# A change to a kernel

A Trainium2 kernel in raw Bass for eight cores. Each change is traced through the code before it is run; then its result is given, and at the end why.

## The inputs

From the reference program:

~~~python
kernel_name = 'mk_sandwich_d1_jaxref_2048_fb4429'
def setup_inputs(seed: int = 0):
    np.random.seed(seed)
    _w = jnp.asarray
    def _L0_attn_setup():
        import jax, jax.numpy as jnp
        import numpy as np
        DIM = 2048
        HEADS = 32
        WINDOW = 8
        B = 4
        N = 197
        def _local_mask(w, n):
            i = jnp.arange(n)[:, None]
            j = jnp.arange(n)[None, :]
            d = jnp.abs(i - j).astype(jnp.float32)
            in_win = (j >= i - w) & (j < i + w)
            return jnp.where(in_win, (w - d / 2.0) / w, 0.0)
        key = jax.random.key(seed)
        k1, k2, k3, k4 = jax.random.split(key, 4)
        x = jax.random.normal(k1, (B, N, DIM), dtype=jnp.float32)
        qkv_w = jax.random.normal(k2, (3 * DIM, DIM), dtype=jnp.float32) * 0.02
        proj_w = jax.random.normal(k3, (DIM, DIM), dtype=jnp.float32) * 0.02
        proj_b = jax.random.normal(k4, (DIM,), dtype=jnp.float32) * 0.02
        return {'x': x, 'qkv_w': qkv_w, 'proj_w': proj_w, 'proj_b': proj_b}
    _L0_attn_in = _L0_attn_setup()
    def _L0_ffn_setup():
        import jax, jax.numpy as jnp
        import numpy as np
        D_IN = 2048
        D_OUT = 2048
        EPS = 1e-05
        key = jax.random.key(seed)
        k_x, k_w = jax.random.split(key)
        x = jax.random.normal(k_x, (8, 2048, D_IN), dtype=jnp.float32)
        weight = jax.random.normal(k_w, (D_OUT, D_IN), dtype=jnp.float32)
        gamma = jnp.ones((D_OUT,), dtype=jnp.float32)
        beta = jnp.zeros((D_OUT,), dtype=jnp.float32)
        ln_weight = jnp.ones((D_IN,), dtype=jnp.float32)
        ln_bias = jnp.zeros((D_IN,), dtype=jnp.float32)
        return {'x': x, 'weight': weight, 'gamma': gamma, 'beta': beta, 'ln_weight': ln_weight, 'ln_bias': ln_bias}
    _L0_ffn_in = _L0_ffn_setup()
    _d = {
        "L0_attn_x": _L0_attn_in["x"],
        "L0_attn_qkv_w": _L0_attn_in["qkv_w"],
        "L0_attn_proj_w": _L0_attn_in["proj_w"],
        "L0_attn_proj_b": _L0_attn_in["proj_b"],
        "L0_ffn_weight": _L0_ffn_in["weight"],
        "L0_ffn_gamma": _L0_ffn_in["gamma"],
        "L0_ffn_beta": _L0_ffn_in["beta"],
        "L0_ffn_ln_weight": _L0_ffn_in["ln_weight"],
        "L0_ffn_ln_bias": _L0_ffn_in["ln_bias"],
    }
    _x0 = _d["L0_attn_x"]
    _d["L0_attn_x"] = jax.random.normal(jax.random.fold_in(jax.random.key(seed), 1), (1, 8192, 2048), dtype=_x0.dtype)
    del _x0
    return _d
~~~

## The kernel

This version passes the check below. Parts that the changes do not touch are left out, as marked.

~~~python
import numpy as np
import ml_dtypes
import concourse.bass as bass
import concourse.mybir as mybir
from concourse.bass_utils import run_bass_kernel_spmd
F32 = mybir.dt.float32
BF16 = mybir.dt.bfloat16
FP8 = mybir.dt.float8e4
U8 = mybir.dt.uint8
AF = mybir.ActivationFunctionType
ALU = mybir.AluOpType
AX = mybir.AxisListType
D = 2048
HD = 64
NCORES = 8
OWN = 1024
HALO = 8
NT = 8
TOK = OWN + 2 * HALO
KWIN = 144
KG = 347
WRAP = 32
BAND = WRAP + 16
SW = NT * BAND
PAIRS = 32
NEG = -1.0e30
EPS = 1e-5
SEQ = 8192
NB = 512
HALFW = 8 * NB
FULLW = 16 * NB
VROW = 8 * 128
V_ITEMS = ([(0, vt) for vt in range(8)] + [(0, 8)] + [(1, vt) for vt in range(8)]
           + [(2, vt) for vt in range(8)] + [(2, 8)] + [(3, vt) for vt in range(8)])
STEPS = 64
ACT_APPLIES = (0, 5, 7)
LEAD = 1
FFN0 = 1 + NT - LEAD
SLOTS = FFN0 + NT
NBANK = 8
HS = 1024
ATT_STRIPS = 27
class Count:
    def __init__(self, nc, name):
        self.sem = nc.alloc_semaphore(name)
        self.n = 0
    def on(self, inst):
        self.n += 1
        inst.then_inc(self.sem, 1)
        return self.n
def build_program():
    nc = bass.Bass("TRN2", target_bir_lowering=False)
    x_hbm = nc.dram_tensor("x_shard", [OWN + 2 * HALO, D], F32, kind="ExternalInput").ap()
    qk_strips = nc.dram_tensor("qk_strips", [32, 128, 16, 128], F32, kind="ExternalInput").ap()
    v_w = nc.dram_tensor("v_w", [4, 4, 128, 4 * NB], F32, kind="ExternalInput").ap()
    proj_wt = nc.dram_tensor("proj_wt", [4, 4, 128, 4 * NB], F32, kind="ExternalInput").ap()
    ffn_wt = nc.dram_tensor("ffn_wt", [D, D], F32, kind="ExternalInput").ap()
    bias_bc = nc.dram_tensor("bias_bc", [3, 128, D], F32, kind="ExternalInput").ap()
    lnwb_bc = nc.dram_tensor("lnwb_bc", [2, 128, D], BF16, kind="ExternalInput").ap()
    masks = nc.dram_tensor("masks", [128, SW], BF16, kind="ExternalInput").ap()
    wrap_in = nc.dram_tensor("wrap_bias", [128, NT * WRAP], BF16, kind="ExternalInput").ap()
    ident_in = nc.dram_tensor("ident", [128, 128], BF16, kind="ExternalInput").ap()
    y_hbm = nc.dram_tensor("y_scratch", [OWN, D], F32, kind="Internal").ap()
    sc_scr = nc.dram_tensor("sc_scr", [1], F32, kind="Internal").ap()
    out_hbm = nc.dram_tensor("out", [OWN, D], F32, kind="ExternalOutput").ap()
    def sem(name):
        return nc.alloc_semaphore(name)
    base = (nc.sbuf_base + 63) // 64 * 64
    at_small = base
# ... lines 70 to 76 left out
    nc.alloc_sbuf_tensor("arena", [128, at_f + size_f - nc.sbuf_base], U8)
    def place(name, cols, dtype, at, rows=128):
        return nc.alloc_sbuf_tensor_at(name, [rows, cols], dtype, offset=at)
    ident = place("identb", 128, BF16, at_small)
# ... lines 81 to 84 left out
    soft = place("soft", 48, F32, at_small + 2176)
    scalev = place("scalev", 1, F32, at_small + 2368)
    colmax = place("colmax", 1, F32, at_small + 2400)
    srow = place("srow", 1, F32, at_small + 2432, rows=1)
    epsv = place("epsv", 1, F32, at_small + 2464)
    eps2 = place("eps2", 1, F32, at_small + 2496)
    attnT = place("attnT", 16 * OWN, BF16, at_attn)
    vwbf = place("vwbf", 2 * FULLW, BF16, at_attn)
    projb = place("projb", D, F32, at_lnp)
    warm = place("warm", 1, F32, at_small + 2592)
    fin = place("fin", 16, F32, at_small + 2528)
    Wp = place("Wp", 4 * FULLW, BF16, at_wp)
    xbuf = place("xbuf", 3 * D, F32, at_wp)
    xbuf3 = place("xbuf3", D, F32, at_f)
    xbuf4 = place("xbuf4", D, F32, at_f + 40960)
    xhalo = place("xhalo", D, F32, at_f + 51840, rows=2 * HALO)
    lnbf = place("lnbf", 2 * D, BF16, at_wp + 24576)
    lnT = place("lnT", 16 * TOK, BF16, at_lnT)
    VTOK = place("VTOK", 16 * VROW, BF16, at_v)
    Wf = place("Wf", 16 * VROW * 2, FP8, at_v)
    fwstage = place("fwstage", 2 * HS, F32, at_f)
    wbf = place("wbf", 4 * D, BF16, at_f + 8192)
    VB = place("VB", 3 * NT * 128, BF16, at_f + 24576)
    wstrip = place("wstrip", 3 * 8 * WRAP, F32, at_f + 30720)
    pn = place("pn", 2 * 8 * WRAP, BF16, at_f + 33792)
    VH = place("VH", D, BF16, at_f + 36352, rows=2 * HALO)
# ... lines 111 to 113 left out
    QT = place("QT", 2 * OWN, BF16, at_f + 51840)
# ... lines 115 to 120 left out
    junk = place("junk", D, BF16, at_f + 65536)
# ... lines 122 to 125 left out
    gam = place("gam", D, F32, at_wp)
    bet = place("bet", D, F32, at_wp + 8192)
# ... lines 128 to 130 left out
    xnT4 = attnT[:].rearrange("p (m c s) -> p m s c", c=128, s=4)
# ... lines 132 to 135 left out
    banks = [nc.alloc_psum_tensor(f"bank{i}", [128, NB], F32) for i in range(8)]
# ... lines 137 to 161 left out
    def xs(u):
        slot = (u - 1) % 5
        if u == 0:
            return xhalo[:]
        return xbuf[:, slot * D:(slot + 1) * D] if slot < 3 else (xbuf3 if slot == 3 else xbuf4)[:]
    def x_rows(u):
        return 2 * HALO if u == 0 else 128
    def x_applied(u):
        count = len([i for i in range(u + 1) if (i in ACT_APPLIES) == (u in ACT_APPLIES)])
        return (applied_s if u in ACT_APPLIES else applied_v), count
    def ls(u):
        return lnbf[:, u % 2 * D:(u % 2 + 1) * D]
    def mvc(u, i, n=1):
        return mv[:, 4 * u + i:4 * u + i + n]
    def x_evac(u, half):
        src = tpx[half].rearrange("p (k c) -> p k c", c=128)
        parts = [(0, 0, 8), (8, 8 + OWN, 8)] if u == 0 else [(0, 8 + 128 * (u - 1), 128)]
        return [(lnT3[:, half * 8:(half + 1) * 8, do:do + wd], src[:, :, so:so + wd]) for so, do, wd in parts]
    def v_evac(n):
        ng, vt = V_ITEMS[n]
        return (VTOK4[:, 4 * ng:4 * ng + 4, vt, :], vbanks[n % 4][:].rearrange("p (h c) -> p h c", c=128))
    def v_by_dve(n):
        return V_ITEMS[n][1] == 8 or n % 2 == 0
    def v_evacuated(n):
        count = len([i for i in range(n + 1) if v_by_dve(i) == v_by_dve(n)])
        return (v_evv if v_by_dve(n) else v_evs), count
# ... lines 188 to 199 left out
    centred = sem("centred")
# ... lines 201 to 209 left out
    def step(g):
        return 0 <= g < STEPS
    def wslot(n):
        return wbf[:, (n % 4) * D:(n % 4 + 1) * D]
    def qt(ph):
        return QT[:, (ph % 2) * OWN:(ph % 2 + 1) * OWN]
    def ktz(ph):
        return KTz[:, (ph % 2) * 2 * TOK:(ph % 2 + 1) * 2 * TOK].rearrange("p (h c) -> p h c", c=TOK)
    def ts4(H):
        return (tstrip[:, (H % 3) * 8 * BAND:(H % 3 + 1) * 8 * BAND]
                .rearrange("p (i h c) -> p i h c", h=2, c=BAND))
    def ws(H):
        return wstrip[:, (H % 3) * 8 * WRAP:(H % 3 + 1) * 8 * WRAP]
    def ws3(H):
        return ws(H).rearrange("p (u c) -> p u c", c=WRAP)
    def ws4(H):
        return ws(H).rearrange("p (i h c) -> p i h c", h=2, c=WRAP)
    def pns(H):
        return pn[:, (H % 2) * 8 * WRAP:(H % 2 + 1) * 8 * WRAP]
    def dm(H):
        return Dm[:, (H % 2) * 32 * WRAP:(H % 2 + 1) * 32 * WRAP]
    def four(ap, H, n):
        b = 4 * (H % 2)
        return ap[:, b * n:(b + 4) * n].rearrange("p (i c) -> p i c", c=n)[:, :, None, :].broadcast_to([128, 4, 2, n])
    def neg_max(H):
        return soft[:, (H % 2) * 24:(H % 2) * 24 + 8]
    def total(H):
        return soft[:, (H % 2) * 24 + 8:(H % 2) * 24 + 16]
    def rtotal(H):
        return soft[:, (H % 2) * 24 + 16:(H % 2) * 24 + 24]
    def each(ap):
        return ap[:, :, None].broadcast_to([128, 8, WRAP])
    def done_groups(G, half):
        return [n for n in range(5 * STEPS // 4) if step(G) and (16 * n + 15) // 10 == 2 * G + half]
    def o_out(H):
        return (attnT4[:, 4 * (H % 2):4 * (H % 2) + 4, H // 2, :],
                obanks[H % 2][:].rearrange("p (i c) -> p i c", c=128))
    def fw_strip(i):
        return ffn_wt[(i // 2) * 128:(i // 2 + 1) * 128, (i % 2) * HS:(i % 2 + 1) * HS]
    def fw_slot(i):
        return fwstage[:, (i % 2) * HS:(i % 2 + 1) * HS]
    def fw_sign(i):
        return Wf[:, (i // 2) * 2 * VROW + (i % 2) * HS:(i // 2) * 2 * VROW + (i % 2 + 1) * HS]
    lead = [("p", t_, ng) for t_, ng in ((0, 0), (0, 1), (1, 0), (1, 1), (2, 0), (2, 1), (0, 2), (1, 2), (2, 2), (0, 3))]
    rest = [("p", t_, ng) for t_ in range(LEAD, NT) for ng in range(4) if ("p", t_, ng) not in lead]
    ffn = [("f", t_, ng) for t_ in range(NT) for ng in range(4)]
    order = lead + rest + ffn
    gidx = {g: i for i, g in enumerate(order)}
# ... lines 258 to 262 left out
    bank_mm = sem("t_bank_mm")
    evacd = sem("t_evacd")
# ... lines 265 to 283 left out
    y_in = [sem("t_y_in0"), sem("t_y_in1")]
    f_made = sem("t_f_made")
    last_made = sem("t_last_made")
    last_sq = sem("t_last_sq")
    last_y = sem("t_last_y")
    last_mean = sem("t_last_mean")
    last_centred = sem("t_last_centred")
    last_out = sem("t_last_out")
    f_sq = sem("t_f_sq")
    f_bias = sem("t_f_bias")
    f_normed = sem("t_f_normed")
    out_made = sem("t_out_made")
    gam_scaled = sem("t_gam_scaled")
    out_done = [sem(f"t_out_done{i}") for i in range(3)]
    v_own = Count(nc, "v_own")
    g_own = Count(nc, "g_own")
    s_own = Count(nc, "s_own")
    def sc(t_, i, n=1):
        return tst[:, t_ * 16 + i:t_ * 16 + i + n]
    def at(t_):
        return abuf[:, (t_ % 3) * D:(t_ % 3 + 1) * D]
    def xb(t_):
        return xnb[:, (t_ % 2) * D:(t_ % 2 + 1) * D]
    def xt(t_):
        return xnblk[:, (t_ % 2) * D:(t_ % 2 + 1) * D]
    def word_blocks(j, a, b):
        return (attnT4[32 * b:32 * b + 32, j].rearrange("p k c -> p (k c)")
                .rearrange("p (m c) -> p m c", c=512)[:, :, 128 * a:128 * a + 128],
                xt(j)[32 * a:32 * a + 32, 512 * b:512 * b + 512].rearrange("p (m c) -> p m c", c=128))
    def ft(t_):
        return fbuf[:, (t_ % 3) * D:(t_ % 3 + 1) * D]
    def yt(t_):
        return ybuf[:, (t_ % 2) * D:(t_ % 2 + 1) * D]
    def bank(i):
        return mbanks[i % NBANK][:]
    def block(ap, ng):
        return ap[:, ng * NB:(ng + 1) * NB]
    def tail_strips(s):
        return range(31, 32) if s == 1 else range(0)
    lead_strips = {6: (27, 28), 8: (29, 30)}
    def job(j):
        return 0 <= j < NT
    with nc.Block() as blk:
        @blk.sync
        def _(q):
# ... lines 329 to 336 left out
            def load_f(i):
                if i >= 2:
                    q.wait_ge(signed, i - 1)
                    q.wait_ge(amaxed, i - 1)
                q.dma_start(out=fw_slot(i), in_=fw_strip(i)).then_inc(fw_in[i % 2], 16)
            def shift_v(ph):
                if ph >= 3:
                    q.wait_ge(o_mm, 2 * (ph - 2))
                done, to = vb_in[ph % 3], VB4[:, ph % 3]
                for a in range(4):
                    q.dma_start(out=to[32 * a + 16:32 * a + 32], in_=VTOK4[32 * a + 16:32 * a + 32, ph]).then_inc(done, 16)
                for a in range(3):
                    q.dma_start(out=to[32 * a:32 * a + 16], in_=VTOK4[32 * a + 32:32 * a + 48, ph]).then_inc(done, 16)
                q.dma_start(out=to[96:112, 0:7, :], in_=VTOK4[0:16, ph, 1:8, :]).then_inc(done, 16)
                q.dma_start(out=to[96:112, 7, :], in_=VH3[:, ph, :]).then_inc(done, 16)
            load_f(0)
# ... lines 353 to 364 left out
            def turn(j):
                q.wait_ge(xn_blk, j + 1)
                for a in range(2):
                    for b in range(4):
                        to, of = word_blocks(j, a, b)
                        q.dma_start(out=to, in_=of).then_inc(xn_low[j], 16)
            def load_y(t_):
                q.wait_ge(y_out, 16 * (t_ + 1))
                if t_ >= 2:
                    q.wait_ge(out_made, t_ - 1)
                q.dma_start(out=yt(t_), in_=y_hbm[128 * t_:128 * t_ + 128, :]).then_inc(y_in[t_ % 2], 16)
# ... lines 376 to 401 left out
            def load_x(u):
                if u >= 6:
                    g_.wait_ge(*x_applied(u - 5))
                g_.dma_start(out=xs(u), in_=x_hbm[HALO + 128 * (u - 1):HALO + 128 * u, :]).then_inc(x_in[u], 16)
            def load_quarter(i):
                c0 = i * 4 * NB
                g_.dma_start(out=vwbf[:, c0:c0 + 4 * NB], in_=v_w[0, i]).then_inc(vq_in[i], 16)
            def load_v(ng):
                g_.dma_start(out=vwbf[:, (ng % 2) * FULLW:(ng % 2 + 1) * FULLW].rearrange("p (q c) -> p q c", q=4),
                             in_=v_w[ng].rearrange("q p c -> p q c")).then_inc(vw_in[ng - 1], 16)
            def load_strip(n):
                if n >= 4:
                    g_.wait_ge(group_mm, 5 * (n // 2 - 1))
                g_.dma_start(out=wslot(n), in_=qk_strips[n // 2 + 16 * (n % 2)].rearrange("p k c -> p (k c)")
                             ).then_inc(qk_in[n % 4], 16)
            def load_proj(ng):
                g_.dma_start(out=Wp[:, ng * FULLW:(ng + 1) * FULLW].rearrange("p (q c) -> p q c", q=4),
                             in_=proj_wt[ng].rearrange("q p c -> p q c")).then_inc(wp_in[ng], 16)
            def wrap(H):
                g_.wait_ge(masked, H + 1)
                first = g_own.on(g_.tensor_add(ws4(H), ts4(H)[:, :, :, 0:WRAP], four(wrapb, H, WRAP)))
                g_.wait_ge(g_own.sem, first)
                g_.tensor_add(ws4(H)[:, :, :, 0:16], ws4(H)[:, :, :, 0:16], ts4(H)[:, :, :, WRAP:BAND]).then_inc(wrapped, 1)
# ... lines 425 to 449 left out
            def centre(H):
                g_.wait_ge(maxed, H + 1)
                g_.tensor_add(ws3(H), ws3(H), each(neg_max(H))).then_inc(centred, 1)
            def norm(H):
                g_.wait_ge(recip, H + 1)
                if H >= 2:
                    g_.wait_ge(turned, H - 1)
                g_.tensor_mul(pns(H).rearrange("p (u c) -> p u c", c=WRAP), ws3(H), each(rtotal(H))).then_inc(normed, 1)
# ... lines 458 to 480 left out
            def xn_high_blocks(c):
                g_.wait_ge(xn_blk, c + 1)
                for a in range(2, 4):
                    for b in range(4):
                        to, of = word_blocks(c, a, b)
                        g_.dma_start(out=to, in_=of).then_inc(xn_high[c], 16)
            def store_y(j):
                g_.dma_start(out=y_hbm[128 * j:128 * j + 128, :], in_=at(j)).then_inc(y_out, 16)
# ... lines 489 to 512 left out
        def _(t):
            def x_transposes(u):
                t.wait_ge(*x_applied(u))
                rows = x_rows(u)
                for half in range(2):
                    if u:
                        t.wait_ge(tx_v if half == 0 else tx_s, u)
                    for k8 in range(8):
                        kc = half * 8 + k8
                        last = t.transpose(tpx[half][:, k8 * 128:k8 * 128 + rows],
                                           ls(u)[0:rows, kc * 128:(kc + 1) * 128], ident[0:rows, 0:rows])
                    last.then_inc(half_tx, 1)
            def v_bank_free(n):
                if n >= 4:
                    t.wait_ge(*v_evacuated(n - 4))
            def v_part(n, i):
                v_tile(n, 4 * i, 4 * i + 4)
# ... lines 530 to 581 left out
            def scores(H):
# ... lines 583 to 589 left out
                for i in range(4):
                    for a in range(4):
                        c0 = 128 * (b0 + i) + 32 * a
                        last = t.matmul(sbanks[H % 2][32 * a:32 * a + 32, 2 * BAND * i:2 * BAND * (i + 1)],
                                        qt(ph)[:, c0:c0 + 32], ktz(ph)[:, :, c0:c0 + BAND], start=True, stop=True)
                last.then_inc(score_mm, 1)
            def values(H):
                ph = H // 2
# ... lines 598 to 604 left out
                for i in range(4):
                    b = 4 * (H % 2) + i
                    for half, rows in ((0, VTOK4[:, ph, b, :]), (1, VB4[:, ph % 3, b, :])):
                        for h in range(2):
                            last = t.matmul(out[64 * h:64 * h + 64, i, :, 16 * half:16 * half + 16],
                                            rows[:, 64 * h:64 * h + 64],
                                            probs[:, :, 2 * i + h, 16 * half:16 * half + 16], start=True, stop=True)
                last.then_inc(o_mm, 1)
            def tail_mm(i, k0, k1):
                stage, t_, ng = order[i]
                for kc in range(k0, k1):
                    if i < 5 and kc in (0, 14, 15):
                        t.wait_ge(o_ev, 2 * max(kc + 1, 14))
                    if kc == 0:
                        if stage == "p" and t_ < 3:
                            t.wait_ge(wp_in[ng], 16)
                        if i >= NBANK:
                            t.wait_ge(evacd, i - NBANK + 1)
                        elif i == 1 or i == 3:
                            t.wait_ge(k_ev, 45 + k_through[i + 1])
                        elif i == 2:
                            t.wait_ge(q_ev, 32)
                        elif i == 7:
                            t.wait_ge(o_ev, PAIRS)
                        elif i == 4 or i == 5:
                            t.wait_ge(masked, PAIRS + i - 5)
                        elif i == 6:
                            t.wait_ge(o_ev, PAIRS - 1)
                    rhs = (Wp[:, (ng * 16 + kc) * NB:(ng * 16 + kc + 1) * NB] if stage == "p"
                           else Wf[:, kc * 2 * VROW + ng * NB:kc * 2 * VROW + (ng + 1) * NB])
                    lhs = attnT4[:, t_, kc, :] if stage == "p" else xnT4[:, 4 * t_ + kc // 4, kc % 4, :]
                    last = t.matmul(bank(i), lhs, rhs,
                                    start=(kc == 0), stop=(kc == 15))
                if k1 == 16:
                    last.then_inc(bank_mm, 1)
            t.wait_ge(ident_in_sem, 16)
            x_transposes(0)
            x_transposes(1)
            x_transposes(2)
            v_part(0, 0)
            x_transposes(3)
            v_part(1, 0)
            v_part(0, 1)
            v_part(1, 1)
            v_part(2, 0)
# ... lines 650 to 696 left out
            def fill(n0, n1):
                for i, kc in early[n0:n1]:
                    tail_mm(i, kc, kc + 1)
# ... lines 700 to 712 left out
                tail_mm(i, 0, 16)
            for s_ in range(1, SLOTS):
                stage, t_ = ("p", s_ - 1 + LEAD) if s_ < FFN0 else ("f", s_ - FFN0)
                if s_ == FFN0:
                    t.wait_ge(signed, 32)
                if stage == "f":
                    t.wait_ge(xn_low[t_], 128)
                    t.wait_ge(xn_high[t_], 128)
                for ng in range(4):
                    if gidx[(stage, t_, ng)] >= len(lead):
                        tail_mm(gidx[(stage, t_, ng)], 0, 16)
        @blk.scalar
        def _(s):
            def x_copy(u):
                s.wait_ge(half_tx, 2 * u + 2)
                for dst, src in x_evac(u, 1):
                    last = s.copy(dst, src)
                last.then_inc(tx_s, 1)
            def v_copy(n):
                s.wait_ge(tile_mm, n + 1)
                if V_ITEMS[n][1] == 8:
                    if n > 8:
                        s.wait_ge(*v_evacuated(8))
                    for i in range(2):
                        s.copy(vhal[32 * i:32 * i + 2 * HALO, :],
                               vbanks[n % 4][64 + 32 * i:64 + 32 * i + 2 * HALO, :]).then_inc(v_half, 1)
                    return
                dst, src = v_evac(n)
                s.copy(dst, src).then_inc(v_evs, 1)
            def qk_copy(gg):
                ph, gi = divmod(gg, 5)
                is_k, c0, wd = groups[gi]
                s.wait_ge(group_mm, gg + 1)
                if ph >= 2:
                    s.wait_ge(score_mm, 2 * (ph - 1))
                if is_k:
                    s.copy(ktz(ph)[0:64, 0, c0:c0 + wd], qkbanks[gg % 3][0:64, 0:wd])
                    s.copy(ktz(ph)[64:128, 1, c0:c0 + wd], qkbanks[gg % 3][64:128, 0:wd]).then_inc(k_ev, 1)
                else:
                    s.copy(qt(ph)[:, c0 - 8:c0 - 8 + wd], qkbanks[gg % 3][:, 0:wd]).then_inc(q_ev, 1)
            def sign(i):
                if i < ATT_STRIPS:
                    s.wait_ge(o_mm, 2 * (i // 2 + 1))
                s.wait_ge(fw_in[i % 2], 16 * (i // 2 + 1))
                s.activation(fw_sign(i), fw_slot(i), AF.Sign, saturate=False).then_inc(signed, 1)
            def rstd(dst, src, n, ready, eps, scale=1.0):
                s.wait_ge(ready, n)
                s.wait_ge(s_own.sem, s_own.on(s.activation(dst, src, AF.Ln, bias=eps[:], scale=scale)))
                return s.activation(dst, dst, AF.Exp, scale=-0.5)
            def x_rstd(u):
                rstd(mvc(u, 2), mvc(u, 1), u + 1, var_ready, epsv).then_inc(rstd_ready, 1)
            def x_apply(u):
                rows = x_rows(u)
                s.wait_ge(var_ready, u + 1)
                s.wait_ge(s_own.sem, s_own.on(s.activation(mvc(u, 2)[0:rows], mvc(u, 1)[0:rows], AF.Ln,
                                                          bias=epsv[0:rows, :])))
                s.wait_ge(s_own.sem, s_own.on(s.activation(mvc(u, 2)[0:rows], mvc(u, 2)[0:rows], AF.Exp, scale=-0.5)))
                s.wait_ge(s_own.sem, s_own.on(s.activation(mvc(u, 3)[0:rows], mvc(u, 0)[0:rows], AF.Identity,
                                                          scale=mvc(u, 2)[0:rows])))
                if u >= 2:
                    s.wait_ge(half_tx, 2 * (u - 2) + 2)
                s.activation(ls(u)[0:rows, :], xs(u), AF.Identity, scale=mvc(u, 2)[0:rows],
                             bias=mvc(u, 3)[0:rows]).then_inc(applied_s, 1)
            s.wait_ge(consts, 3)
            s.activation(warm[:], warm[:], AF.Exp)
# ... lines 778 to 803 left out
            def expo(H):
                s.wait_ge(centred, H + 1)
                s.activation(ws(H), ws(H), AF.Exp).then_inc(exped, 1)
            def o_copy(H):
                s.wait_ge(o_mm, H + 1)
                dst, src = o_out(H)
                s.copy(dst, src).then_inc(o_ev, 1)
# ... lines 811 to 831 left out
            for n, strips in lead_strips.items():
                s.wait_ge(evacd, n + 1)
                for i in strips:
                    sign(i)
            for s_ in range(1, SLOTS + 1):
                todo = list(tail_strips(s_))
                j, u = s_ - 1, s_ - FFN0 - 1
                if job(j):
                    s.wait_ge(evacd, gidx[("p", j, 3)] + 1)
                    if j:
                        s.wait_ge(y_sq, j)
                    s.activation(junk[:], at(j), AF.Square, accum_out=sc(j, 4)).then_inc(a_sq, 1)
                if s_ == FFN0:
                    s.wait_ge(max_in, 16)
                    s.wait_ge(gb_in[0], 16)
                    s.activation(gam[:], gam[:], AF.Identity, scale=scalev[:]).then_inc(gam_scaled, 1)
                if 0 <= u < NT - 1:
                    s.wait_ge(f_made, u + 1)
# ... lines 850 to 853 left out
                    else:
                        s.wait_ge(f_sq, u)
                    s.activation(junk[:], ft(u), AF.Square, accum_out=sc(u, 14)).then_inc(f_sq, 1)
                if job(j):
                    rstd(sc(j, 7), sc(j, 6), j + 1, a_var, epsv).then_inc(a_rstd, 1)
                for i in todo:
                    sign(i)
                if 0 <= u < NT - 1:
                    rstd(sc(u, 14), sc(u, 14), u + 1, f_var, epsv).then_inc(f_rstd, 1)
                    s.wait_ge(f_bias, u + 1)
                    s.activation(ft(u), ft(u), AF.Identity, bias=sc(u, 15), scale=sc(u, 14)).then_inc(f_normed, 1)
                if u == NT - 2:
                    s.wait_ge(f_sq, NT - 1)
                    for ng in range(4):
                        if ng == 3:
                            s.wait_ge(y_in[(NT - 1) % 2], 16 * ((NT - 1) // 2 + 1))
                            s.activation(yt(NT - 1), yt(NT - 1), AF.Identity, bias=sc(NT - 1, 8), scale=-1.0
                                         ).then_inc(last_y, 1)
                        s.wait_ge(last_made, ng + 1)
                        s.activation(block(junk, ng), block(ft(NT - 1), ng), AF.Square,
                                     accum_out=fin[:, 4 + ng:5 + ng]).then_inc(last_sq, 1)
                if u == NT - 1:
                    s.wait_ge(last_sq, 4)
                    s.wait_ge(f_var, NT)
                    s.wait_ge(s_own.sem, s_own.on(s.activation(fin[:, 11:12], fin[:, 7:8], AF.Ln, bias=fin[:, 12:13],
                                                              scale=1.0 / D)))
                    s.activation(fin[:, 11:12], fin[:, 11:12], AF.Exp, scale=-0.5).then_inc(f_rstd, 1)
                    s.wait_ge(last_mean, 1)
                    for ng in (2, 3):
                        s.activation(block(ft(u), ng), block(ft(u), ng), AF.Identity,
                                     bias=fin[:, 13:14]).then_inc(last_centred, 1)
                if job(j):
                    s.wait_ge(y_made, j + 1)
                    s.wait_ge(a_sq, j + 1)
                    if job(u):
                        s.wait_ge(f_sq, u + 1)
                    s.activation(junk[:], at(j), AF.Square, accum_out=sc(j, 10)).then_inc(y_sq, 1)
                    rstd(sc(j, 12), sc(j, 12), j + 1, y_var, eps2, 1.0 + EPS).then_inc(y_rstd, 1)
        @blk.vector
        def _(v):
            def then(inst):
                v.wait_ge(v_own.sem, v_own.on(inst))
            def x_stats(u):
                rows = x_rows(u)
                v.wait_ge(x_in[u], 32 if u == 0 else 16)
                for c in range(4):
                    done = v_own.on(v.bn_stats(bnst[0:rows, 24 * u + 6 * c:24 * u + 6 * c + 6],
                                               xs(u)[:, c * NB:(c + 1) * NB]))
                v.wait_ge(v_own.sem, done)
                if u not in ACT_APPLIES:
                    v.bn_aggr(mvc(u, 0, 2)[0:rows], bnst[0:rows, 24 * u:24 * u + 24]).then_inc(var_ready, 1)
                    return
                then(v.bn_aggr(mvc(u, 0, 2)[0:rows], bnst[0:rows, 24 * u:24 * u + 24]))
                v.tensor_scalar(mvc(u, 0)[0:rows], mvc(u, 0)[0:rows], -1.0, None, ALU.mult).then_inc(var_ready, 1)
            def x_apply(u):
                if u >= 2:
                    v.wait_ge(half_tx, 2 * (u - 2) + 2)
                v.wait_ge(rstd_ready, len([i for i in range(u + 1) if i not in ACT_APPLIES]))
                v.tensor_scalar(ls(u), xs(u), mvc(u, 0), mvc(u, 2), ALU.subtract, ALU.mult).then_inc(applied_v, 1)
            def x_copy(u):
                v.wait_ge(half_tx, 2 * u + 1)
                for dst, src in x_evac(u, 0):
                    last = v.tensor_copy(dst, src)
                last.then_inc(tx_v, 1)
            def v_copy(n):
                ng, vt = V_ITEMS[n]
                v.wait_ge(tile_mm, n + 1)
                if vt == 8:
                    for i in range(2):
                        v.wait_ge(v_half, 2 * (n // 16) + i + 1)
                        rows = slice(32 * i, 32 * i + 2 * HALO)
                        last = v.tensor_add(VH[:, (ng + i) * NB:(ng + i + 1) * NB], vbanks[n % 4][rows, :], vhal[rows, :])
                    last.then_inc(v_evv, 1)
                    return
                dst, src = v_evac(n)
                v.tensor_copy(dst, src).then_inc(v_evv, 1)
            def mask(H):
                if H >= 3:
                    v.wait_ge(wrapped, H - 2)
                v.wait_ge(score_mm, H + 1)
                v.tensor_mul(ts4(H), sbanks[H % 2][:, 0:8 * BAND].rearrange("p (i h c) -> p i h c", h=2, c=BAND),
                             four(maskm, H, BAND)).then_inc(masked, 1)
            def amax(i):
                v.wait_ge(fw_in[i % 2], 16 * (i // 2 + 1))
                v.reduce_max(amaxc[:, i:i + 1], fw_slot(i), axis=AX.X,
                             apply_absolute_value=True).then_inc(amaxed, 1)
# ... lines 940 to 976 left out
            def top(H):
                v.wait_ge(wrapped, H + 1)
                v.reduce_max(neg_max(H), ws3(H), axis=AX.X, negate=True).then_inc(maxed, 1)
            def sums(H):
                v.wait_ge(exped, H + 1)
                then(v.reduce_sum(total(H), ws3(H), axis=AX.X))
                v.reciprocal(rtotal(H), total(H)).then_inc(recip, 1)
            def turn(H):
                v.wait_ge(normed, H + 1)
                if H >= 2:
                    v.wait_ge(o_mm, H - 1)
                for a in range(4):
                    rows = slice(32 * a, 32 * a + 32)
                    last = v.transpose(dm(H)[rows, 256 * a:256 * a + 256], pns(H)[rows, :])
                last.then_inc(turned, 1)
# ... lines 992 to 1012 left out
            def evac(t_, ng):
                i = gidx[("p", t_, ng)]
                v.wait_ge(bank_mm, i + 1)
                v.scalar_tensor_tensor(at(t_)[:, ng * NB:(ng + 1) * NB], bank(i), 1.0,
                                       projb[:, ng * NB:(ng + 1) * NB], ALU.mult, ALU.add,
                                       accum_out=sc(t_, ng)).then_inc(evacd, 1)
            def evac_ffn(t_, ng):
                i = gidx[("f", t_, ng)]
                if ng == 0 and t_ >= 3:
                    v.wait_ge(out_done[t_ % 3], 16 * (t_ // 3))
                v.wait_ge(bank_mm, i + 1)
                v.tensor_mul(ft(t_)[:, ng * NB:(ng + 1) * NB], bank(i),
                             gam[:, ng * NB:(ng + 1) * NB]).then_inc(evacd, 1)
            def stats_of(total_, squares, mean, var, sq_sem, n, var_sem):
                then(v.tensor_scalar(mean, total_, 1.0 / D, None, ALU.mult))
                then(v.tensor_mul(total_, mean, mean))
                v.wait_ge(sq_sem, n)
                v.tensor_scalar(var, squares, 1.0 / D, total_, ALU.mult, ALU.subtract).then_inc(var_sem, 1)
            v.wait_ge(projb_in, 16)
            for n, (stage, t_, ng) in enumerate(lead):
# ... lines 1033 to 1036 left out
            v.wait_ge(lnp_in[1], 16)
            for s_ in range(1, SLOTS + 1):
                j, c, u, p = s_ - 1, s_ - 2, s_ - FFN0, s_ - FFN0 - 1
                def take(ng):
                    if s_ < FFN0:
                        if ng == 0 and s_ >= 3:
                            v.wait_ge(y_out, 16 * (s_ - 2))
                        if ("p", s_, ng) not in lead:
                            evac(s_, ng)
                    elif s_ < SLOTS:
                        evac_ffn(u, ng)
                    if u == NT - 1:
                        v.wait_ge(evacd, gidx[("f", u, ng)] + 1)
                        v.scalar_tensor_tensor(block(ft(u), ng), block(ft(u), ng), 1.0, block(bet, ng), ALU.mult, ALU.add,
                                               accum_out=fin[:, ng:ng + 1]).then_inc(last_made, 1)
                if s_ == 2:
                    v.wait_ge(amaxed, 32)
                    v.reduce_max(colmax[:], amaxc[:, 0:32], axis=AX.X).then_inc(col_max, 1)
                if job(c):
                    v.wait_ge(y_sq, c + 1)
                    then(v.scalar_tensor_tensor(ymid[:], at(c), sc(c, 11), lnw[:], ALU.subtract, ALU.mult))
                    v.wait_ge(y_rstd, c + 1)
                    v.scalar_tensor_tensor(xb(c), ymid[:], sc(c, 12), lnb[:], ALU.mult, ALU.add).then_inc(xn_made, 1)
                    if c == 0:
                        v.wait_ge(signed, 32)
# ... lines 1062 to 1068 left out
                if s_ == FFN0:
                    v.wait_ge(gam_scaled, 1)
                    v.wait_ge(gb_in[1], 16)
                if job(j):
                    v.wait_ge(evacd, gidx[("p", j, 3)] + 1)
                    then(v.reduce_sum(sc(j, 9), sc(j, 0, 4), axis=AX.X))
                    stats_of(sc(j, 9), sc(j, 4), sc(j, 5), sc(j, 6), a_sq, j + 1, a_var)
                take(0)
                if p == NT - 1:
                    v.wait_ge(last_made, 4)
                    summed = v_own.on(v.reduce_sum(fin[:, 8:9], fin[:, 0:4], axis=AX.X))
                    v.wait_ge(last_sq, 3)
                    part = v_own.on(v.reduce_sum(fin[:, 14:15], fin[:, 4:7], axis=AX.X))
                    v.wait_ge(v_own.sem, summed)
                    square = v_own.on(v.tensor_mul(fin[:, 9:10], fin[:, 8:9], fin[:, 8:9]))
                    v.wait_ge(v_own.sem, part)
                    v.wait_ge(v_own.sem, square)
                    then(v.tensor_scalar(fin[:, 10:11], fin[:, 14:15], 1.0 / D, EPS, ALU.mult, ALU.add))
                    v.scalar_tensor_tensor(fin[:, 12:13], fin[:, 9:10], -1.0 / (D * D), fin[:, 10:11],
                                           ALU.mult, ALU.add).then_inc(f_var, 1)
                    v.tensor_scalar(fin[:, 13:14], fin[:, 8:9], -1.0 / D, None, ALU.mult).then_inc(last_mean, 1)
                    v.wait_ge(last_mean, 1)
                    v.wait_ge(last_sq, 4)
                    for ng in (0, 1):
                        centred = v_own.on(v.tensor_scalar(block(ft(p), ng), block(ft(p), ng), fin[:, 13:14], None, ALU.add))
                    v.wait_ge(v_own.sem, centred)
                    v.wait_ge(f_rstd, NT)
                    v.wait_ge(last_y, 1)
                    for ng in range(4):
                        if ng >= 2:
                            v.wait_ge(last_centred, ng - 1)
                        v.scalar_tensor_tensor(block(ft(p), ng), block(ft(p), ng), fin[:, 11:12], block(yt(p), ng),
                                               ALU.mult, ALU.subtract).then_inc(out_made, 1)
                    continue
                if job(p):
                    v.wait_ge(f_made, p + 1)
                    stats_of(sc(p, 13), sc(p, 14), sc(p, 15), sc(p, 14), f_sq, p + 1, f_var)
                if job(j):
                    v.wait_ge(a_rstd, j + 1)
                    v.tensor_mul(sc(j, 8), sc(j, 5), sc(j, 7))
                    v.wait_ge(xre_in, 16 * (j + 1))
                    v.wait_ge(a_sq, j + 1)
                    v.scalar_tensor_tensor(at(j), at(j), sc(j, 7), xre[:], ALU.mult, ALU.add,
                                           accum_out=sc(j, 9)).then_inc(y_made, 1)
                for i in tail_strips(s_):
                    amax(i)
                take(1)
                if job(p):
                    v.wait_ge(f_rstd, p + 1)
                    then(v.tensor_mul(sc(p, 15), sc(p, 15), sc(p, 14)))
                    v.tensor_scalar(sc(p, 15), sc(p, 15), sc(p, 8), -1.0, ALU.add, ALU.mult).then_inc(f_bias, 1)
                take(2)
                if job(j):
                    if s_ < FFN0 - 1:
                        take(3)
                    v.wait_ge(y_made, j + 1)
                    stats_of(sc(j, 9), sc(j, 10), sc(j, 11), sc(j, 12), y_sq, j + 1, y_var)
                def residual():
                    v.wait_ge(y_in[p % 2], 16 * (p // 2 + 1))
                    v.wait_ge(f_normed, p + 1)
                    v.tensor_add(ft(p), ft(p), yt(p)).then_inc(out_made, 1)
                if job(p) and u == NT - 1:
                    residual()
                if not (job(j) and s_ < FFN0 - 1):
                    take(3)
                if 0 <= u < NT - 1:
                    v.wait_ge(evacd, gidx[("f", u, 3)] + 1)
                    v.scalar_tensor_tensor(ft(u), ft(u), 1.0, bet[:], ALU.mult, ALU.add,
                                           accum_out=sc(u, 13)).then_inc(f_made, 1)
                if job(p) and u < NT - 1:
                    residual()
    return nc
_NC_CACHE = {}
def column_blocks(w):
    return np.ascontiguousarray(w.T.reshape(4, 4, 128, 4, NB).transpose(3, 0, 2, 1, 4).reshape(4, 4, 128, 4 * NB))
def _host_prep(L0_attn_x, L0_attn_qkv_w, L0_attn_proj_w, L0_attn_proj_b,
               L0_ffn_weight, L0_ffn_gamma, L0_ffn_beta, L0_ffn_ln_weight,
               L0_ffn_ln_bias):
    bf = ml_dtypes.bfloat16
# ... lines 1148 to 1198 left out
def kernel(**inputs):
    in_maps = _host_prep(**inputs)
    if "nc" not in _NC_CACHE:
        _NC_CACHE["nc"] = build_program()
    nc = _NC_CACHE["nc"]
    res = run_bass_kernel_spmd(nc, in_maps, core_ids=list(range(NCORES)))
    out = np.concatenate([np.asarray(res.results[c]["out"]) for c in range(NCORES)], axis=0)
    return out.reshape(1, SEQ, D).astype(np.float32)
~~~

## The check

Each version is built for the chip and then run in the instruction-level simulator with its race detector on. The run must end, and the outputs must be finite and agree with the reference within bounds. A version can fail by a data race, a semaphore race, a deadlock, NaN or inf, wrong values, a read of memory that it has not written, or a refusal by the build. The simulator fills memory that was never written with NaN and refuses most reads of bytes that still belong to an earlier tile.

## Change 1, to the kernel above

~~~diff
--- before.py
+++ after.py
@@ -39,6 +39,7 @@
 SLOTS = FFN0 + NT
 NBANK = 8
 HS = 1024
+HALFB = NB // 2
 ATT_STRIPS = 27
 class Count:
     def __init__(self, nc, name):
@@ -91,8 +92,8 @@
     attnT = place("attnT", 16 * OWN, BF16, at_attn)
     vwbf = place("vwbf", 2 * FULLW, BF16, at_attn)
     projb = place("projb", D, F32, at_lnp)
-    warm = place("warm", 1, F32, at_small + 2592)
-    fin = place("fin", 16, F32, at_small + 2528)
+    warm = place("warm", 1, F32, at_small + 256)
+    fin = place("fin", 20, F32, at_small + 2528)
     Wp = place("Wp", 4 * FULLW, BF16, at_wp)
     xbuf = place("xbuf", 3 * D, F32, at_wp)
     xbuf3 = place("xbuf3", D, F32, at_f)
@@ -294,6 +295,7 @@
     f_normed = sem("t_f_normed")
     out_made = sem("t_out_made")
     gam_scaled = sem("t_gam_scaled")
+    last_half = sem("t_last_bank_half_mm")
     out_done = [sem(f"t_out_done{i}") for i in range(3)]
     v_own = Count(nc, "v_own")
     g_own = Count(nc, "g_own")
@@ -637,6 +639,15 @@
                                     start=(kc == 0), stop=(kc == 15))
                 if k1 == 16:
                     last.then_inc(bank_mm, 1)
+            def last_group():
+                i, t_ = len(order) - 1, NT - 1
+                t.wait_ge(evacd, i - NBANK + 1)
+                for half, done in ((0, last_half), (1, bank_mm)):
+                    for kc in range(16):
+                        c0 = kc * 2 * VROW + 3 * NB + HALFB * half
+                        last = t.matmul(bank(i)[:, HALFB * half:HALFB * (half + 1)], xnT4[:, 4 * t_ + kc // 4, kc % 4, :],
+                                        Wf[:, c0:c0 + HALFB], start=(kc == 0), stop=(kc == 15))
+                    last.then_inc(done, 1)
             t.wait_ge(ident_in_sem, 16)
             x_transposes(0)
             x_transposes(1)
@@ -719,7 +730,9 @@
                     t.wait_ge(xn_low[t_], 128)
                     t.wait_ge(xn_high[t_], 128)
                 for ng in range(4):
-                    if gidx[(stage, t_, ng)] >= len(lead):
+                    if s_ == SLOTS - 1 and ng == 3:
+                        last_group()
+                    elif gidx[(stage, t_, ng)] >= len(lead):
                         tail_mm(gidx[(stage, t_, ng)], 0, 16)
         @blk.scalar
         def _(s):
@@ -869,17 +882,23 @@
                             s.wait_ge(y_in[(NT - 1) % 2], 16 * ((NT - 1) // 2 + 1))
                             s.activation(yt(NT - 1), yt(NT - 1), AF.Identity, bias=sc(NT - 1, 8), scale=-1.0
                                          ).then_inc(last_y, 1)
-                        s.wait_ge(last_made, ng + 1)
-                        s.activation(block(junk, ng), block(ft(NT - 1), ng), AF.Square,
-                                     accum_out=fin[:, 4 + ng:5 + ng]).then_inc(last_sq, 1)
+                        if ng < 3:
+                            s.wait_ge(last_made, ng + 1)
+                            s.activation(block(junk, ng), block(ft(NT - 1), ng), AF.Square,
+                                         accum_out=fin[:, ng:ng + 1]).then_inc(last_sq, 1)
+                    for half, to in ((0, 3), (1, 7)):
+                        cols = slice(3 * NB + HALFB * half, 3 * NB + HALFB * (half + 1))
+                        s.wait_ge(last_made, 4 + half)
+                        s.activation(junk[:, cols], ft(NT - 1)[:, cols], AF.Square,
+                                     accum_out=fin[:, to:to + 1]).then_inc(last_sq, 1)
                 if u == NT - 1:
-                    s.wait_ge(last_sq, 4)
+                    s.wait_ge(last_sq, 5)
                     s.wait_ge(f_var, NT)
                     s.wait_ge(s_own.sem, s_own.on(s.activation(fin[:, 11:12], fin[:, 7:8], AF.Ln, bias=fin[:, 12:13],
                                                               scale=1.0 / D)))
                     s.activation(fin[:, 11:12], fin[:, 11:12], AF.Exp, scale=-0.5).then_inc(f_rstd, 1)
                     s.wait_ge(last_mean, 1)
-                    for ng in (2, 3):
+                    for ng in (1, 2, 3):
                         s.activation(block(ft(u), ng), block(ft(u), ng), AF.Identity,
                                      bias=fin[:, 13:14]).then_inc(last_centred, 1)
                 if job(j):
@@ -1043,12 +1062,20 @@
                             v.wait_ge(y_out, 16 * (s_ - 2))
                         if ("p", s_, ng) not in lead:
                             evac(s_, ng)
-                    elif s_ < SLOTS:
+                    elif s_ < SLOTS and not (u == NT - 1 and ng == 3):
                         evac_ffn(u, ng)
-                    if u == NT - 1:
+                    if u == NT - 1 and ng < 3:
                         v.wait_ge(evacd, gidx[("f", u, ng)] + 1)
                         v.scalar_tensor_tensor(block(ft(u), ng), block(ft(u), ng), 1.0, block(bet, ng), ALU.mult, ALU.add,
-                                               accum_out=fin[:, ng:ng + 1]).then_inc(last_made, 1)
+                                               accum_out=fin[:, 15 + ng:16 + ng]).then_inc(last_made, 1)
+                    elif u == NT - 1:
+                        for half, (done, n) in enumerate(((last_half, 1), (bank_mm, len(order)))):
+                            c0 = HALFB * half
+                            cols = slice(3 * NB + c0, 3 * NB + c0 + HALFB)
+                            v.wait_ge(done, n)
+                            then(v.tensor_mul(ft(u)[:, cols], bank(len(order) - 1)[:, c0:c0 + HALFB], gam[:, cols]))
+                            v.scalar_tensor_tensor(ft(u)[:, cols], ft(u)[:, cols], 1.0, bet[:, cols], ALU.mult, ALU.add,
+                                                   accum_out=fin[:, 18 + half:19 + half]).then_inc(last_made, 1)
                 if s_ == 2:
                     v.wait_ge(amaxed, 32)
                     v.reduce_max(colmax[:], amaxc[:, 0:32], axis=AX.X).then_inc(col_max, 1)
@@ -1075,10 +1102,10 @@
                     stats_of(sc(j, 9), sc(j, 4), sc(j, 5), sc(j, 6), a_sq, j + 1, a_var)
                 take(0)
                 if p == NT - 1:
-                    v.wait_ge(last_made, 4)
-                    summed = v_own.on(v.reduce_sum(fin[:, 8:9], fin[:, 0:4], axis=AX.X))
-                    v.wait_ge(last_sq, 3)
-                    part = v_own.on(v.reduce_sum(fin[:, 14:15], fin[:, 4:7], axis=AX.X))
+                    v.wait_ge(last_made, 5)
+                    summed = v_own.on(v.reduce_sum(fin[:, 8:9], fin[:, 15:20], axis=AX.X))
+                    v.wait_ge(last_sq, 4)
+                    part = v_own.on(v.reduce_sum(fin[:, 14:15], fin[:, 0:4], axis=AX.X))
                     v.wait_ge(v_own.sem, summed)
                     square = v_own.on(v.tensor_mul(fin[:, 9:10], fin[:, 8:9], fin[:, 8:9]))
                     v.wait_ge(v_own.sem, part)
@@ -1088,15 +1115,13 @@
                                            ALU.mult, ALU.add).then_inc(f_var, 1)
                     v.tensor_scalar(fin[:, 13:14], fin[:, 8:9], -1.0 / D, None, ALU.mult).then_inc(last_mean, 1)
                     v.wait_ge(last_mean, 1)
-                    v.wait_ge(last_sq, 4)
-                    for ng in (0, 1):
-                        centred = v_own.on(v.tensor_scalar(block(ft(p), ng), block(ft(p), ng), fin[:, 13:14], None, ALU.add))
-                    v.wait_ge(v_own.sem, centred)
+                    v.wait_ge(last_sq, 5)
+                    then(v.tensor_scalar(block(ft(p), 0), block(ft(p), 0), fin[:, 13:14], None, ALU.add))
                     v.wait_ge(f_rstd, NT)
                     v.wait_ge(last_y, 1)
                     for ng in range(4):
-                        if ng >= 2:
-                            v.wait_ge(last_centred, ng - 1)
+                        if ng:
+                            v.wait_ge(last_centred, ng)
                         v.scalar_tensor_tensor(block(ft(p), ng), block(ft(p), ng), fin[:, 11:12], block(yt(p), ng),
                                                ALU.mult, ALU.subtract).then_inc(out_made, 1)
                     continue
@@ -1112,22 +1137,28 @@
                                            accum_out=sc(j, 9)).then_inc(y_made, 1)
                 for i in tail_strips(s_):
                     amax(i)
-                take(1)
-                if job(p):
+                def bias():
                     v.wait_ge(f_rstd, p + 1)
                     then(v.tensor_mul(sc(p, 15), sc(p, 15), sc(p, 14)))
                     v.tensor_scalar(sc(p, 15), sc(p, 15), sc(p, 8), -1.0, ALU.add, ALU.mult).then_inc(f_bias, 1)
+                def residual():
+                    v.wait_ge(y_in[p % 2], 16 * (p // 2 + 1))
+                    v.wait_ge(f_normed, p + 1)
+                    v.tensor_add(ft(p), ft(p), yt(p)).then_inc(out_made, 1)
+                if u == NT - 1:
+                    bias()
+                take(1)
+                if u == NT - 1:
+                    residual()
+                if job(p) and u < NT - 1:
+                    bias()
                 take(2)
                 if job(j):
                     if s_ < FFN0 - 1:
                         take(3)
                     v.wait_ge(y_made, j + 1)
                     stats_of(sc(j, 9), sc(j, 10), sc(j, 11), sc(j, 12), y_sq, j + 1, y_var)
-                def residual():
-                    v.wait_ge(y_in[p % 2], 16 * (p // 2 + 1))
-                    v.wait_ge(f_normed, p + 1)
-                    v.tensor_add(ft(p), ft(p), yt(p)).then_inc(out_made, 1)
-                if job(p) and u == NT - 1:
+                if job(p) and NT - 3 <= u < NT - 1:
                     residual()
                 if not (job(j) and s_ < FFN0 - 1):
                     take(3)
@@ -1135,7 +1166,7 @@
                     v.wait_ge(evacd, gidx[("f", u, 3)] + 1)
                     v.scalar_tensor_tensor(ft(u), ft(u), 1.0, bet[:], ALU.mult, ALU.add,
                                            accum_out=sc(u, 13)).then_inc(f_made, 1)
-                if job(p) and u < NT - 1:
+                if job(p) and u < NT - 3:
                     residual()
     return nc
 _NC_CACHE = {}
~~~

### Trace

1. The hunks, in order.
- `HALFB = NB // 2` is 256.
- `warm` moves from at_small+2592 to at_small+256; `fin` grows from 16 to 20 F32 (64 to 80 bytes).
- New semaphore `last_half`.
- New `last_group()` on TensorE: order index 63, PSUM bank 7, two column halves.
- Dispatch: `s_ == SLOTS - 1 and ng == 3` calls `last_group()`.
- ScalarE: squares of the last tile go to fin 0, 1, 2, 3, 7; `last_sq` reaches 5; blocks 1, 2, 3 are centred.
- VectorE `take`: sums go to fin 15..19; two half evacuations of bank 7; `last_made` reaches 5.
- VectorE final block: new counts; it centres block 0 only.
- `bias()` and `residual()` are placed differently for the last slots.

2. Placement. `fin` now spans at_small+2528..2608, over the old `warm` at 2592, which has moved. `ident` is 128 BF16, 256 bytes, so `warm` begins just after it. What lies between 256 and 2176 is in left-out lines 81 to 84, and the end of the small region is in lines 70 to 76, so overlap can be neither shown nor excluded. The writer of `warm` is also left out. The tensors used but not printed (mv, bnst, tst, amaxc) need 144 + 864 + 512 + 128 = 1648 of 1920 bytes, which leaves room for a hole. This stays open, without evidence of a fault.

3. Indices of the last group. `len(order)` is 32 + 32 = 64, so i = 63, and `bank(63)` is `mbanks[7]`. `t.wait_ge(evacd, i - NBANK + 1)` asks for 56, which the evacuation of order 55 gives; that was the last user of bank 7. VectorE still increments evacd for 0..62, so 56 arrives. The waits on `xn_low[7]` and `xn_high[7]` come before the ng loop. For kc = 0, half 1, c0 = 0 + 1536 + 256 = 1792 and the slice ends at 2048; for kc = 15, 15·2048 + 1792 to 32768, the end of Wf. Shapes: output [128, 256], moving [128, 256]. These are legal.

4. Do the two accumulation groups in bank 7 damage each other? Half 0 runs kc 0..15 to its end before half 1's `start=True`. The Trainium skill's PSUM page says such a first matmul clears the written bits of the whole bank but not the data. Half 0 needs no further accumulation, and its 256 columns keep their values. The values survive.

5. Is bank 7 touched by two engines at once? TensorE order is:
`last.then_inc(done, 1)` with done = last_half after half 0's sixteenth matmul, then at once half 1's kc = 0..15 into `bank(i)[:, 256:512]`. Between the halves there is no wait.
VectorE order is `v.wait_ge(done, n)` with (last_half, 1), then `tensor_mul(ft(u)[:, cols], bank(len(order) - 1)[:, 0:256], gam[:, cols])`. Only the second turn waits for `bank_mm` at 64.
So the read of columns 0..255 is released when half 0 completes, while the sixteen matmuls of half 1 write columns 256..511 of the same bank. The bytes are disjoint, but the bank is the same, and both accesses cover all 128 partitions, hence all four quadrants.

6. Can an order close this? TensorE's half 1 waits on nothing that VectorE signals after the read; its only wait is evacd 56. VectorE's first read does not wait for bank_mm. Neither direction has an edge. The PSUM page says the collision rule works by bank and 32-partition quadrant, that disjoint columns still collide for a TensorE write against a VectorE read, and that the chip neither stalls nor arbitrates. VectorE has done `take(2)` beforehand and may arrive late, but nothing obliges it to arrive after half 1. The first-half wait exists so that the read runs during half 1's matmuls.

7. Does the earlier code already share a bank this way? In `v_copy`, ScalarE reads rows 64 and 96 upward while VectorE reads rows 0 or 32 upward of the same bank: different quadrants. The other evacuations wait on a whole bank's `bank_mm` and TensorE waits on `evacd`. The overlap in step 5 is therefore new in kind.

8. Squares and sums. VectorE increments last_made 1, 2, 3 for ng 0..2, then 4 and 5 for the halves. ScalarE waits ng + 1 for ng < 3, and 4, 5 for the halves: matching. Squares land at fin 0, 1, 2, 3 and 7; `last_sq` 4 covers `fin[:, 0:4]`, and 5 covers column 7, read by ScalarE's Ln. Sums are fin 15..19, reduced by `fin[:, 15:20]` after last_made 5. Columns 8..14 keep their other roles. No column has two live meanings.

9. The half multiply and its add. `then(v.tensor_mul(...))` waits for completion before the add reads the same ft columns. For ft(7), `out_done[1]` was awaited at ng 0. In the removed path the add waited on evacd 64; now `then` replaces it, and no printed wait asks for evacd 64 any more.

10. Centring. VectorE handles block 0 under `then`; ScalarE increments last_centred 1, 2, 3 for blocks 1, 2, 3, and VectorE waits ng for each. ScalarE reaches these after f_rstd 8, which needs f_var 8, incremented by VectorE before it waits. No cycle.

11. Slot 15: FFN0 = 8, u = 7, p = 6. `stats_of` gives f_var 7, then `bias()` waits f_rstd 7, and ScalarE gives it before its last_made loop. `residual()` after take(1) waits f_normed 7, which ScalarE issues after f_bias 7, also before that loop. TensorE does not wait on either. No deadlock.
Slots 13 and 14 (u = 5, 6) do the residual before take(3); u < 5 does it at the end; u = 7 after take(1). Each p = 0..6 has exactly one residual, in order, so out_made counts stay 1..7, then 8..11. Store lines are left out, but the counts have not changed.

12. Weighing. Counts, values and order of the tail close. The placement of `warm` cannot be judged. The decisive item is bank 7: VectorE's read of the first half is unordered with TensorE's writes to the second half, in the same bank and quadrants. That is a PSUM bank conflict on the printed lines, and the forecast is that the race detector reports it. The remaining doubt is whether it looks at banks or at bytes only.

Verdict before the run: it fails with a data race (chance of passing: 17 in 100).

### Result

The version failed with a data race.

~~~text
PsumBankConflict: PSUM bank conflict (core 0): DVE READ(bank6) and the earlier PE WRITE(bank6) both use PSUM bank 6, partitions 0-31, and nothing orders them: the earlier instruction is PE instruction #4064 and engine DVE is only synchronized with PE instructions through #4048.
Prior Instruction I-5567 :  PE Matmult out=[dt.float32@bank6_set+256:[[512, 128], [1, 256]]] in=[dt.float8e4@Wf_67_set+32512:[[32768, 128], [1, 256]], dt.bfloat16@attnT_54_set+15875:[[16384, 128], [4, 128]]] start_tensor_calc=False stop_tensor_calc=True tile_size=(128, 128) tile_position=(0, 0)  update:S[t_bank_mm]++1
Current Instruction I-7573 : DVE TensorTensor out=[dt.float32@fbuf_91_set+3584:[[6144, 128], [1, 256]]] in=[dt.float32@bank6_set:[[512, 128], [1, 256]], dt.float32@gam_89_set+1536:[[2048, 128], [1, 256]]] op=AluOpType.mult  update:S[v_own]++1
~~~

## Trying a fix

Steps 5 and 6 found this. PE #4048 and #4064 are sixteen matmuls apart, the second ending half 1 (`Wf` +32512, `bank6` +256), while DVE I-7573 reads half 0. `bank6` is likely `mbanks[7]`. Half 1 needs another free bank; waiting for `bank_mm` would lose the split.

~~~diff
--- before.py
+++ after.py
@@ -642,9 +642,9 @@
             def last_group():
                 i, t_ = len(order) - 1, NT - 1
-                t.wait_ge(evacd, i - NBANK + 1)
                 for half, done in ((0, last_half), (1, bank_mm)):
+                    t.wait_ge(evacd, i + half - NBANK + 1)
                     for kc in range(16):
                         c0 = kc * 2 * VROW + 3 * NB + HALFB * half
-                        last = t.matmul(bank(i)[:, HALFB * half:HALFB * (half + 1)], xnT4[:, 4 * t_ + kc // 4, kc % 4, :],
+                        last = t.matmul(bank(i + half)[:, HALFB * half:HALFB * (half + 1)], xnT4[:, 4 * t_ + kc // 4, kc % 4, :],
                                         Wf[:, c0:c0 + HALFB], start=(kc == 0), stop=(kc == 15))
                     last.then_inc(done, 1)
@@ -1074,5 +1074,5 @@
                             cols = slice(3 * NB + c0, 3 * NB + c0 + HALFB)
                             v.wait_ge(done, n)
-                            then(v.tensor_mul(ft(u)[:, cols], bank(len(order) - 1)[:, c0:c0 + HALFB], gam[:, cols]))
+                            then(v.tensor_mul(ft(u)[:, cols], bank(len(order) - 1 + half)[:, c0:c0 + HALFB], gam[:, cols]))
                             v.scalar_tensor_tensor(ft(u)[:, cols], ft(u)[:, cols], 1.0, bet[:, cols], ALU.mult, ALU.add,
                                                    accum_out=fin[:, 18 + half:19 + half]).then_inc(last_made, 1)
~~~

Half 0 stays in `mbanks[7]` and half 1 moves to `mbanks[0]`, whose last user is order 56. Its evacuation gives `evacd` 57, in slot 14, before VectorE waits for the last group, so the new wait adds no cycle. Writer and reader both use `bank(63 + half)`, and no later group needs either bank. The later `fin` counts match; the end of `fin` against a left-out offset remains the main doubt. Chance of passing: 88 in 100.

The patched version passed the check.

The run confirms that the check now accepts the whole patched version, the placements of `warm` and `fin` included; it was not run on a chip. The patch cures the fault: the halves use separate banks, and the early read is kept. It adds one wait, `evacd` 57, before half 1. The try's "likely `mbanks[7]`" can be firmer: the named write goes to `bank(63)`, which is `mbanks[7]`. No other printed place needs mending.

## Why change 1 failed

The rule is from the Trainium skill's PSUM page: collisions go by bank and 32-partition quadrant, disjoint columns included. Before the change, the whole-bank `bank_mm` wait ahead of `evac_ffn`'s read protected this bank.

A chip would be harmed whenever the accesses overlap: the page reports an error status and wrong read data. This kernel on a chip: not run.

The trace in hindsight. Steps 5 and 6 decided it, by the real cause.

Step 1 is false in "PSUM bank 7", and the label recurs in steps 3, 4, 5 and 12: `bank(63)` is `mbanks[7]`, but the message names PSUM bank 6. The order of `mbanks` is in left-out lines, so the physical number was a guess.

Step 7 is false in "The other evacuations wait on a whole bank's `bank_mm`": `v_copy` waits on `tile_mm`, `qk_copy` on `group_mm`, `x_copy` on `half_tx`. Its "TensorE waits on `evacd`" fails there too: `x_transposes` waits on `tx_v` and `tx_s`, and `v_bank_free` on the semaphore that `v_evacuated` returns.

Step 2 rested on left-out lines. Its "The writer of `warm` is also left out" is true only of the first write, since `s.activation(warm[:], warm[:], AF.Exp)` is printed and writes `warm`. The patched version keeps `warm` at `at_small + 256`, so the check accepts that placement. Step 12's doubt is settled: the detector compares banks, not only bytes. The counts in steps 8, 10 and 11 hold.

To carry over. When a change signals part of a PSUM bank early so that another engine can evacuate it, check whether TensorE still writes other columns of that bank in the same quadrants; disjoint columns do not separate the accesses.
